# A change to a kernel

A Trainium2 kernel in raw Bass. Each change is traced through the code before it is run; then its result is given, and at the end why.

## The inputs

The reference program's inputs, by name, type and shape:

~~~text
x: float32 [8, 512, 256]
cond_1024: float32 [8, 256]
L0_cond_router_w: float32 [8, 256]
L0_cond_router_t_w: float32 [8, 256]
L0_cond_router_bias: float32 [8]
L0_cond_sw1: float32 [512, 256]
L0_cond_sw3: float32 [512, 256]
L0_cond_sw2: float32 [256, 512]
L0_cond_rw1: float32 [8, 128, 256]
L0_cond_rw2: float32 [8, 256, 128]
L1_cond_W1: float32 [256, 256]
L1_cond_b1: float32 [256]
L1_cond_W2: float32 [256, 256]
L1_cond_b2: float32 [256]
L2_cond_base_up: float32 [256, 256]
L2_cond_base_down: float32 [256, 256]
L2_cond_ln_gamma: float32 [256]
L2_cond_ln_beta: float32 [256]
L2_cond_W1: float32 [256, 256]
L2_cond_bias1: float32 [256]
L2_cond_W2: float32 [256, 8192]
L2_cond_bias2: float32 [8192]
L3_cond_Wxz: float32 [256, 256]
L3_cond_bxz: float32 [256]
L3_cond_Whz: float32 [256, 256]
L3_cond_bhz: float32 [256]
L3_cond_Wxr: float32 [256, 256]
L3_cond_bxr: float32 [256]
L3_cond_Whr: float32 [256, 256]
L3_cond_bhr: float32 [256]
L3_cond_Wxh: float32 [256, 256]
L3_cond_bxh: float32 [256]
L3_cond_Whh: float32 [256, 256]
L3_cond_bhh: float32 [256]
L3_cond_Whq: float32 [256, 256]
L3_cond_bhq: float32 [256]
~~~

## The kernel

This version passes the check below. Parts that the changes do not touch are left out, as marked.

~~~python
from contextlib import ExitStack
import numpy as np
import concourse.bass as bass
from concourse import mybir
ALU = mybir.AluOpType
ACT = mybir.ActivationFunctionType
F32 = mybir.dt.float32
BF16 = mybir.dt.bfloat16
F16 = mybir.dt.float16
U32 = mybir.dt.uint32
AX_X = mybir.AxisListType.X
AX_XY = mybir.AxisListType.XY
P = 128
B, T, D = 8, 512, 256
KC = D // P
TOK = P
STEPS = TOK // B
BLOCKS = T // STEPS
HS = 512
EXPERTS, HR = 8, 128
RANK = 8
BR = B * RANK
ADAPT = 4 * RANK * D
XPARTS = 3
HPARTS = 2
W_TOP, S_TOP = 14, 12
GATE_OPS = 13
Z, R, H = range(3)
EPS_GATE, EPS_LN = 1e-9, 1e-5
LEAST_PEAK = 2.0 ** -40
EXPONENT_BITS = 0x7F800000
def count(m, per, extra=0):
    return m[0] * (2 * per) + ((m[1] + 1) * per + extra)
# ... lines 34 to 39 left out
def build(nc, a, out):
    with ExitStack() as ctx:
        def sb(name, shape, dt=F32):
            return ctx.enter_context(nc.sbuf_tensor(name, shape, dt))
        def ps(name, shape=(P, 512), dt=F32):
            return ctx.enter_context(nc.psum_tensor(name, list(shape), dt))
        def sem(name):
            return ctx.enter_context(nc.semaphore(name))
# ... lines 48 to 56 left out
        l1w2 = sb("l1w2", [P, KC, D])
        l1b = sb("l1b", [P, 2, KC])
# ... lines 59 to 61 left out
        aw2 = sb("aw2", [P, KC, ADAPT])
        lnab = sb("lnab", [P, 3, KC])
        abias = sb("abias", [BR, 4, D])
        wx = sb("wx", [P, 3, KC, D])
        wh = sb("wh", [P, 3, KC, D])
        wrest = sb("wrest", [P, 3, KC, D])
# ... lines 68 to 79 stand in the diff
        condT = cond_tok[:, :, 0:B]
        cond = sb("cond", [B, D])
        tbias = sb("tbias", [P, EXPERTS])
        l1pre = sb("l1pre", [P, KC, B])
        l1sig = sb("l1sig", [P, KC, B])
        l1h = sb("l1h", [P, KC, B])
# ... lines 86 to 92 left out
        wrow = sb("wrow", [B, ADAPT])
        low = sb("low", [BR, 4, D])
        a2b1 = sb("a2b1", [P, 2, KC, BR])
# ... lines 96 to 115 left out
        pe_e = sb("pe_e", [P, 2, 4 * TOK])
        ge = sb("ge", [P, 2, 4 * TOK])
        x1 = sb("x1", [P, KC, TOK])
        x2 = sb("x2", [P, KC, TOK])
        g2 = sb("g2", [P, KC, TOK])
# ... lines 121 to 127 stand in the diff
        rhp = sb("rhp", [P, KC, HPARTS, B], F16)
        peak = sb("peak", [P, 4])
        peak4 = sb("peak4", [4, 1])
        peakd = sb("peakd", [4, 4])
        ones4 = sb("ones4", [4, P])
        power = sb("power", [P, 4])
        inv = sb("inv", [P, 4])
        wscale = sb("wscale", [P, 3])
        sscale = sb("sscale", [P, 1])
        xscale = sb("xscale", [P, 3])
# ... lines 138 to 141 left out
        rg = sb("rg", [P, KC, B])
        zg = sb("zg", [P, KC, B])
        zsum = sb("zsum", [P, KC, B])
        zh = sb("zh", [P, KC, B])
# ... lines 146 to 173 stand in the diff
        split_w, setup_pe, setup_act, setup_dve, wrow_dve, adapt_pe, lowT_pe, ready_dve = (
# ... lines 175 to 191 stand in the diff
                             "rh_low", "zsum_done", "zm_done", "fresh_done", "st_hi", "st_all", "st_low"))
        block = ctx.enter_context(nc.Block())
        def blocks(eng, body):
            body((0, 0), 0, False, True, True)
# ... lines 196 to 204 left out
        def _(sp):
# ... lines 206 to 216 left out
            for k in range(KC):
                sp.dma_start(aw2[:, k], a["aw2"][:, k], max_dma_last_dim=8192).then_inc(ad2_in, 16)
            sp.dma_start(down[:], a["down"]).then_inc(l2_in, 16)
            sp.dma_start(up[:], a["up"]).then_inc(l2_in, 16)
            for g in range(3):
                sp.dma_start(wx[:, g], a["wx"][g]).then_inc(wx_in, 16)
            sp.dma_start(wq[:], a["wq"]).then_inc(wq_in, 16)
            for i in range(4):
                sp.wait_ge(wrow_dve, 4 * (i + 1))
                for b in range(B):
                    src = wrow[b:b + 1, i * RANK * D:(i + 1) * RANK * D].rearrange("b (r d) -> b r d", r=RANK)
                    sp.dma_start(low[b * RANK:(b + 1) * RANK, i, :], src).then_inc(low_in, 16)
        @block.gpsimd
        def _(pool):
            pool.dma_start(xt[:, 0], a["xT"][:, :, 0:TOK]).then_inc(x_in[0], 16)
            pool.dma_start(ident[:], a["ident"]).then_inc(const_in, 16)
            pool.dma_start(iota[:], a["iota"]).then_inc(const_in, 16)
            pool.dma_start(own[:], a["own"]).then_inc(const_in, 16)
            pool.dma_start(rbias[:], a["rbias"].partition_broadcast(P)).then_inc(const_in, 16)
            pool.dma_start(xt[:, 1], a["xT"][:, :, TOK:2 * TOK]).then_inc(x_in[1], 16)
            for g in range(3):
                pool.dma_start(wh[:, g], a["wh"][g]).then_inc(rec_in, 16)
# ... lines 239 to 246 stand in the diff
            pool.wait_ge(setup_dve, 3)
            pool.tensor_tensor(lnv[:, 2:3], lnv[:, 0:1], lnv[:, 1:2], ALU.pow).then_inc(setup_pool, 1)
            def exp_scores(m):
                pool.wait_ge(score_in, count(m, 1))
                pool.tensor_tensor(expn[:], euler[:], score[:], ALU.pow).then_inc(score_exp, 1)
            pool.memset(euler[:], float(np.e)).then_inc(setup_pool, 1)
            pool.wait_ge(setup_pool, 2)
            exp_scores((0, 0))
            pool.wait_ge(scales_done, 1)
            for g in range(3):
                pool.tensor_scalar(wrest[:, g], wh[:, g], wscale[:, g:g + 1], None, ALU.mult).then_inc(split_w, 1)
# ... lines 258 to 263 stand in the diff
            def xcols(m):
                at = token_start(m)
                return at if type(at) is int else pool.snap(at)
            def load_x(at, par):
                pool.dma_start(xt[:, par], a["xT"][:, :, bass.ds(at, TOK)]).then_inc(x_in[par], 16)
            def store(m):
# ... lines 270 to 275 stand in the diff
            def body(m, par, has_y, has_l23, has_l0):
                if has_l0 and not (type(m[0]) is int and m[1] + 3 >= BLOCKS):
                    x_block = xcols(later(m, 3))
                    pool.wait_ge(x1_done, count(later(m, 1), 1))
# ... lines 280 to 288 left out
        def _(pe):
            def mm(o, w, x, start, stop):
                return pe.matmul(o, w, x, start=start, stop=stop, skip_group_check=True)
# ... lines 292 to 296 left out
            def up_chunks(ps_, w, par, chunks, done, last):
# ... lines 298 to 301 left out
                if last:
                    i.then_inc(done, 1)
            def spread_gates(m, ps_, experts, done, last):
                pe.wait_ge(gating, count(m, GATE_OPS))
                for e in experts:
                    i = mm(ps_[:, e % 4 * TOK:(e % 4 + 1) * TOK], comb[:, e:e + 1].to_broadcast([P, P]), ident[:],
                           True, True)
                if last:
                    i.then_inc(done, 1)
            def l0_out(half, kind, chunks, start=False, done=None):
# ... lines 312 to 315 left out
                if done is not None:
                    i.then_inc(done, 1)
            def mid_base(m):
                pe.wait_ge(x2_done, count(m, 1))
# ... lines 320 to 323 left out
            def low_in_rank(w, x, done):
                for k in range(KC):
                    i = mm(low_ps, a2b1[:, w, k], x[:, k], False, k == KC - 1)
                i.then_inc(done, 1)
            def mid_low(m):
                pe.wait_ge(um_done, count(m, 1))
                for half in range(KC):
                    i = mm(mid_ps[:, half], low[:, 3, half * P:(half + 1) * P], um[:], False, True)
                i.then_inc(mid_done, 1)
            def up_base(m):
                pe.wait_ge(g2_done, count(m, 1))
                for half in range(KC):
                    for k in range(KC):
                        mm(mid_ps[:, half], up[:, k, half * P:(half + 1) * P], g2[:, k], half == 0 and k == 0, False)
            def up_low(m):
                pe.wait_ge(vm_done, count(m, 1))
# ... lines 340 to 360 stand in the diff
                        i = mm(p_[:, half], whp[:, wpart, g, k, half * P:(half + 1) * P], view[:, k, part], False,
                               last is not None)
                if last is not None:
# ... lines 364 to 395 stand in the diff
                m1, m2 = later(m, 1), later(m, 2)
                if has_l0:
                    if s == 0:
                        scores(m2, par)
                    if s == 3:
                        up_chunks(A1, sw1, par, (2,), a1_done, False)
                    if s == 6:
                        up_chunks(A3, sw3, par, (3,), a3_done, True)
                    if s == 7:
                        up_chunks(E47, rw1, par, (4,), ex47_done, False)
                    if s == 8:
                        up_chunks(E47, rw1, par, (5,), ex47_done, False)
                    if s == 9:
                        pe.wait_ge(sa_done, count(m2, 1))
                        up_chunks(A1, rw1, par, (0,), ex03_done, False)
# ... lines 411 to 417 stand in the diff
                        l0_out(0, "s", (2, 3))
                    if s == 14:
                        l0_out(1, "s", (2, 3))
                    if s == 15:
                        pe.wait_ge(ge03_done, count(m2, 1))
# ... lines 423 to 432 left out
            def between_steps(m, par, s, has_y, has_l23, has_l0):
                m1, m2 = later(m, 1), later(m, 2)
                q = 1 - par
                if has_l23:
                    if s == 0:
                        mid_base(m1)
                    if s == 3:
# ... lines 440 to 454 stand in the diff
                    if s == 2:
                        up_chunks(A1, sw1, par, (0, 1), a1_done, False)
                    if s == 4:
                        up_chunks(A1, sw1, par, (3,), a1_done, True)
                        up_chunks(A3, sw3, par, (0,), a3_done, False)
                    if s == 5:
                        up_chunks(A3, sw3, par, (1, 2), a3_done, False)
                    if s == 8:
                        up_chunks(E47, rw1, par, (6, 7), ex47_done, True)
# ... lines 464 to 475 stand in the diff
                        pe.wait_ge(ge47_done, count(m2, 1))
                        l0_out(0, "r", (4, 5, 6, 7))
                    if s == 14:
                        l0_out(1, "r", (4, 5, 6, 7))
# ... lines 480 to 500 left out
            pe.wait_ge(ready_dve, 1)
            for k in range(KC):
                i = mm(E47[:, k * B:(k + 1) * B], cn[:, k * P:(k + 1) * P], ident[0:B, 0:B], True, True)
            i.then_inc(setup_pe, 1)
# ... lines 505 to 511 stand in the diff
            pe.wait_ge(ready_dve, 3)
            for half in range(KC):
                for k in range(KC):
                    i = mm(E5[:, half * B:(half + 1) * B], aw1[:, k, half * P:(half + 1) * P], cT[:, k],
                           k == 0, k == KC - 1)
            i.then_inc(setup_pe, 1)
            def l0_whole_a(m, par):
                scores(m, par)
# ... lines 520 to 530 stand in the diff
                l0_out(1, "s", (0, 1, 2, 3))
                pe.wait_ge(ge47_done, count(m, 1))
                l0_out(0, "r", (4, 5, 6, 7))
                l0_out(1, "r", (4, 5, 6, 7))
                pe.wait_ge(ge03_done, count(m, 1))
                l0_out(0, "r", (0, 1, 2, 3))
                l0_out(1, "r", (0, 1, 2, 3), done=l0_done)
# ... lines 538 to 553 stand in the diff
            l0_whole_b((0, 0), 0)
# ... lines 555 to 561 stand in the diff
            m0 = (0, 0)
            pe.wait_ge(l2_in, 32)
            mid_base(m0)
            low_in_rank(0, x2, u_done)
            l0_whole_a((0, 1), 1)
            mid_low(m0)
            up_base(m0)
# ... lines 569 to 583 stand in the diff
            y_out((0, BLOCKS - 1), 1)
        @block.scalar
        def _(act):
            def func(o, i, f, **kw):
                return act.activation(o, i, f, **kw)
            def tanh_a1(m):
                act.wait_ge(a1_done, count(m, 1))
                func(sig1[:], A1[:, :], ACT.Tanh, scale=0.5).then_inc(a1_sig, 1)
            def gelu_experts(m, group, p_, ready, done):
                act.wait_ge(ready, count(m, 1))
                func(pe_e[:, group], p_[:, :], ACT.Gelu).then_inc(done, 1)
# ... lines 595 to 618 stand in the diff
                    if s == 9:
                        gelu_experts(m2, 1, E47, ex47_done, pe47_done)
                    if s == 11:
                        gelu_experts(m2, 0, A1, ex03_done, pe03_done)
            tanh_scale = [act.alloc_register(f"tanh_scale{g}") for g in range(3)]
# ... lines 624 to 635 stand in the diff
            act.wait_ge(setup_pe, 5)
            for half in range(KC):
                i = func(ah[:, half], E5[:, half * B:(half + 1) * B], ACT.Gelu, bias=lnab[:, 2, half:half + 1])
            i.then_inc(setup_act, 1)
            act.wait_ge(setup_dve, 8)
            func(l1sig[:], l1pre[:], ACT.Tanh, scale=0.5).then_inc(setup_act, 1)
            m0, m1 = (0, 0), (0, 1)
            tanh_a1(m0)
            gelu_experts(m0, 1, E47, ex47_done, pe47_done)
            gelu_experts(m0, 0, A1, ex03_done, pe03_done)
# ... lines 646 to 656 stand in the diff
        @block.vector
        def _(dve):
            def add_router_bias(m):
                dve.wait_ge(scores_done, count(m, 1))
                dve.scalar_tensor_tensor(score[:], score_ps, -1.0, tbias[:], ALU.mult, ALU.subtract)\
                   .then_inc(score_in, 1)
            def gate_op(m, k):
                if k == 0:
                    dve.wait_ge(score_exp, count(m, 1))
                    i = dve.tensor_scalar(exp1[:], expn[:], 1.0, None, ALU.add)
                else:
                    dve.wait_ge(gating, count(m, GATE_OPS, k - GATE_OPS))
# ... lines 669 to 697 left out
                i.then_inc(gating, 1)
            def silu_a1(m):
                dve.wait_ge(a1_sig, count(m, 1))
                dve.scalar_tensor_tensor(sa[:], sig1[:], 1.0, A1[:, :], ALU.add, ALU.mult).then_inc(sa_done, 1)
            def times_a3(m):
                dve.wait_ge(a3_done, count(m, 1))
                dve.wait_ge(sa_done, count(m, 1))
                dve.tensor_tensor(gs[:], sa[:], A3[:, :], ALU.mult).then_inc(gs_done, 1)
            def times_gate(m, group, p_, ready, mine, done):
                dve.wait_ge(ready, count(m, 1))
                dve.wait_ge(mine, count(m, 1))
                dve.tensor_tensor(ge[:, group], pe_e[:, group], p_[:, :], ALU.mult).then_inc(done, 1)
            def finish_l0(m, par):
                dve.wait_ge(l0_done, count(m, 1))
                dve.scalar_tensor_tensor(x1[:], l0_ps, 1.0 / 6.0, xt[:, par], ALU.mult, ALU.add).then_inc(x1_done, 1)
            def l1(m):
                dve.wait_ge(x1_done, count(m, 1))
                g = gate2[:].unsqueeze(2).to_broadcast([P, KC, STEPS, B])
                dve.tensor_tensor(x2[:].rearrange("p k (t b) -> p k t b", b=B),
                                  x1[:].rearrange("p k (t b) -> p k t b", b=B), g, ALU.mult).then_inc(x2_done, 1)
            def keep_own(m, dst, ready, done):
                dve.wait_ge(ready, count(m, 1))
                dve.tensor_tensor(dst[:], own[:], low_ps, ALU.mult).then_inc(done, 1)
# ... lines 721 to 734 stand in the diff
                    dve.wait_ge(stored, count(m, 16, -16))
                for half in range(KC):
                    i = dve.scalar_tensor_tensor(osb[:, half], y_ps[:, half], bq[:, half:half + 1], x3[:, par, half],
                                                 ALU.add, ALU.add)
                i.then_inc(out_done, 1)
            def early(m, par, s, has_y, has_l23, has_l0):
                m1, m2 = later(m, 1), later(m, 2)
                q = 1 - par
                if has_l23:
                    if s == 0:
                        finish_l0(m1, q)
                    if s == 2:
                        keep_own(m1, um, u_done, um_done)
                    if s == 5:
# ... lines 749 to 758 stand in the diff
                    if s == 1:
                        add_router_bias(m2)
                    if s == 4:
                        gate_op(m2, 0)
                    if s == 6:
                        silu_a1(m2)
                    if s == 5:
                        gate_op(m2, 2)
                    if s == 7:
                        gate_op(m2, 6)
                    if s == 8:
                        times_a3(m2)
# ... lines 771 to 777 stand in the diff
                m1, m2 = later(m, 1), later(m, 2)
                q = 1 - par
# ... lines 780 to 789 stand in the diff
                            gate_op(m2, k)
            def body(m, par, has_y, has_l23, has_l0):
                for s in range(STEPS):
                    n = step_count(m, s)
                    bp, bs = before(par, s)
                    old = hist[:, bp, :, bs * B:(bs + 1) * B]
                    new = hist[:, par, :, s * B:(s + 1) * B]
                    early(m, par, s, has_y, has_l23, has_l0)
# ... lines 798 to 805 stand in the diff
                    dve.wait_ge(zg_done, n)
                    dve.tensor_scalar(zm[:], zg[:], -1.0, sscale[:], ALU.add, ALU.mult).then_inc(zm_done, 1)
                    dve.wait_ge(zm_done, n)
                    dve.scalar_tensor_tensor(zh[:], zg[:], 1.0, old, ALU.add, ALU.mult)
                    dve.wait_ge(ht_done, n)
                    dve.tensor_tensor(fresh[:], zm[:], ht[:], ALU.mult).then_inc(fresh_done, 1)
# ... lines 812 to 814 left out
                    dve.scalar_tensor_tensor(new, zh[:], 0.5, fresh[:], ALU.mult, ALU.subtract).then_inc(st_all, 1)
                    dve.wait_ge(st_all, n + 1)
                    dve.tensor_tensor(state[:, :, 1], new, state[:, :, 0], ALU.subtract).then_inc(st_low, 1)
            c_ = [0]
            def link(i):
                c_[0] += 1
                i.then_inc(setup_dve, 1)
                dve.wait_ge(setup_dve, c_[0])
# ... lines 823 to 827 left out
            dve.wait_ge(setup_pool, 1)
            dve.tensor_scalar(cn[:], cond[:], meanvar[:, 0:1], lnv[:, 2:3], ALU.subtract, ALU.mult).then_inc(ready_dve, 1)
# ... lines 830 to 837 left out
            dve.scalar_tensor_tensor(l1h[:], l1sig[:], 1.0, l1pre[:], ALU.add, ALU.mult).then_inc(ready_dve, 1)
            dve.wait_ge(setup_pe, 3)
            dve.wait_ge(ad_in, 32)
            for k in range(KC):
                i = dve.tensor_scalar(cT[:, k], E47[:, k * B:(k + 1) * B], lnab[:, 0, k:k + 1], lnab[:, 1, k:k + 1],
                                      ALU.mult, ALU.add)
# ... lines 844 to 856 stand in the diff
                for g in range(3):
                    dve.tensor_reduce(peak[:, g:g + 1], wh[:, g], AX_XY, ALU.max, apply_absolute_value=True)\
                       .then_inc(peaks_dve, 1)
                dve.tensor_reduce(peak[:, 3:4], condT, AX_XY, ALU.max, apply_absolute_value=True).then_inc(peaks_dve, 1)
# ... lines 861 to 871 stand in the diff
                dve.wait_ge(peaks_dve, 9)
                dve.reciprocal(inv[:], power[:]).then_inc(peaks_dve, 1)
                dve.wait_ge(peaks_dve, 10)
                dve.tensor_scalar(wscale[:], inv[:, 0:3], 2.0 ** W_TOP, None, ALU.mult)
                dve.tensor_scalar(sscale[:], inv[:, 3:4], 2.0 ** S_TOP, None, ALU.mult)
                dve.tensor_scalar(qscale[:], power[:, 3:4], 0.5 * 2.0 ** -S_TOP, None, ALU.mult)
                for g, times, half in ((Z, 2.0, 0.5), (R, 2.0, 0.5), (H, 4.0, 1.0)):
                    top = 2.0 ** (W_TOP + S_TOP) * times
                    dve.tensor_scalar(xscale[:, g:g + 1], inv[:, g:g + 1], inv[:, 3:4], top, ALU.mult, ALU.mult)
                    i = dve.tensor_scalar(unscale[:, g:g + 1], power[:, g:g + 1], power[:, 3:4], half / top,
                                          ALU.mult, ALU.mult)
# ... lines 883 to 890 stand in the diff
            def l0_whole_a(m):
                add_router_bias(m)
                gates_whole(m)
# ... lines 894 to 900 stand in the diff
            l0_whole_a(m0)
# ... lines 902 to 908 stand in the diff
            dve.tensor_scalar(state[:, :, 0], condT, sscale2[:], None, ALU.mult).then_inc(st_hi, 1)
            dve.tensor_scalar(last, condT, sscale2[:], None, ALU.mult).then_inc(st_all, 1)
            dve.wait_ge(st_all, 1)
            dve.tensor_tensor(state[:, :, 1], last, state[:, :, 0], ALU.subtract).then_inc(st_low, 1)
            l0_whole_b(m0)
            finish_l0(m0, 0)
            l1(m0)
            dve.wait_ge(low_in, 4 * B * 16)
# ... lines 917 to 932 stand in the diff
def kernel(**inputs):
    import concourse.bacc as _bacc
    from concourse.bass_utils import run_bass_kernel_spmd as _run
    f = {k: np.asarray(v) for k, v in inputs.items()}
    def rows(w):
        return np.ascontiguousarray(w.reshape(-1, P, w.shape[-1]).transpose(1, 0, 2))
    def vec(v):
        return v.reshape(KC, P).T
    g3 = ("z", "r", "h")
    L0, L1, L2, L3 = ("L0_cond_", "L1_cond_", "L2_cond_", "L3_cond_")
    w2 = f[L2 + "W2"].reshape(D, 4, D, RANK).transpose(0, 1, 3, 2).reshape(D, ADAPT)
    tok = np.arange(TOK)
    arrays = {
# ... lines 946 to 953 left out
        "l1b": np.stack([vec(f[L1 + "b1"]), vec(f[L1 + "b2"])], 1),
        "down": rows(f[L2 + "base_down"]), "up": rows(f[L2 + "base_up"].T),
        "aw1": rows(f[L2 + "W1"]), "aw2": rows(w2),
        "lnab": np.stack([vec(f[L2 + n]) for n in ("ln_gamma", "ln_beta", "bias1")], 1),
        "abias": f[L2 + "bias2"].reshape(4, D, RANK).transpose(2, 0, 1),
# ... lines 959 to 966 stand in the diff
        "own": (np.arange(BR)[:, None] // RANK == tok[None] % B).astype(np.float32),
    }
    nc = _bacc.Bacc("TRN2", target_bir_lowering=False, num_devices=1)
# ... lines 970 to 979 left out
~~~

## The check

Each version is built for the chip and then run in the instruction-level simulator with its race detector on. The run must end, and the outputs must be finite and agree with the reference within bounds. A version can fail by a data race, a semaphore race, a deadlock, NaN or inf, wrong values, a read of memory that it has not written, or a refusal by the build. The simulator fills memory that was never written with NaN and refuses most reads of bytes that still belong to an earlier tile.

## Change 1, to the kernel above

~~~diff
--- before.py
+++ after.py
@@ -68,12 +68,10 @@
         whp = sb("whp", [P, HPARTS, 3, KC, D], F16)
         wq = sb("wq", [P, KC, D])
         wqh = sb("wqh", [P, KC, D])
-        bx = sb("bx", [P, 3, KC])
-        bh = sb("bh", [P, 3, KC])
-        bxh = sb("bxh", [P, 3, KC])
+        brow = sb("brow", [XPARTS, 3, D], BF16)
+        ones_row = sb("ones_row", [XPARTS, TOK], BF16)
         bq = sb("bq", [P, KC])
         ident = sb("ident", [P, P])
-        identb = sb("identb", [P, P], BF16)
         iota = sb("iota", [P, EXPERTS])
         own = sb("own", [BR, TOK])
         cond_tok = sb("cond_tok", [P, KC, TOK])
@@ -121,7 +119,10 @@
         um = sb("um", [BR, TOK])
         vm = sb("vm", [BR, TOK])
         x3 = sb("x3", [P, 2, KC, TOK])
-        xp = aw2[:, 0, 0:2 * XPARTS * 3 * KC * TOK].rearrange("p (u a g k t) -> p u a g k t", u=2, a=XPARTS, g=3, k=KC)
+        bx = whp[0:XPARTS, 1].rearrange("p g k d -> p (g k d)").bitcast(F32).rearrange("p (g d) -> p g d", g=3)
+        bh = low[0:XPARTS, 0:3]
+        bpart = ge[0:XPARTS].rearrange("p u c -> p (u c)").bitcast(BF16)[:, 0:2 * 3 * D]\
+            .rearrange("p (u g d) -> p u g d", u=2, g=3)
         hist = aw2[:, 1, 0:2 * KC * TOK].rearrange("p (u k t) -> p u k t", u=2, k=KC)
         state = sb("state", [P, KC, HPARTS, B], F16)
         rh = sb("rh", [P, KC, B])
@@ -146,28 +147,24 @@
         ht = sb("ht", [P, KC, B])
         fresh = sb("fresh", [P, KC, B])
         osb = sb("osb", [P, KC, TOK])
-        xpv = xp.bitcast(BF16)
-        def xp_part(par, part, g, s):
-            return xpv[:, par, part, g, :, 2 * s * B + 1:2 * (s + 1) * B:2]
         def before(par, s):
             return (par, s - 1) if s else (1 - par, STEPS - 1)
-        p_r, p_z, p_h = ps("p_r"), ps("p_z"), ps("p_h")
-        bank = [ps(f"bank{i}") for i in range(5)]
-        A1, A3, E47, D4, E5 = bank
-        pr = p_r[:, 0:KC * B].rearrange("p (k c) -> p k c", k=KC)
-        ph = p_h[:, 0:KC * B].rearrange("p (k c) -> p k c", k=KC)
-        pz = p_z[:, 0:KC * XPARTS * B].rearrange("p (k a c) -> p k a c", k=KC, a=XPARTS)
-        y_ps = D4[:, 0:KC * TOK].rearrange("p (k t) -> p k t", k=KC)
-        score_ps = D4[:, KC * TOK:KC * TOK + EXPERTS]
+        gate_rh = [ps(f"gate_rh{i}") for i in range(2)]
+        gate_z = [ps(f"gate_z{i}") for i in range(2)]
+        rh_ps = [t[:, :].rearrange("p (g k t) -> p g k t", g=2, k=KC) for t in gate_rh]
+        z_ps = [t[:, :].rearrange("p (a k t) -> p a k t", a=HPARTS, k=KC) for t in gate_z]
+        A1, A3, E47, E5 = (ps(f"bank{i}") for i in range(4))
+        spare = (gate_rh[0], gate_z[0], gate_rh[1])
+        y_ps = E47[:, 0:KC * TOK].rearrange("p (k t) -> p k t", k=KC)
+        score_ps = E47[:, KC * TOK:KC * TOK + EXPERTS]
         l0_ps = E5[:, 0:KC * TOK].rearrange("p (k t) -> p k t", k=KC)
         mid_ps = E5[:, 0:KC * TOK].rearrange("p (k t) -> p k t", k=KC)
         low_ps = E5[0:BR, KC * TOK:(KC + 1) * TOK]
-        proj_ps = E5[:, :].rearrange("p (g k t) -> p g k t", g=2, k=KC)
         cond_in, l1_in, ad_in, ad2_in, l0_in, l0r_in, l2_in, rec_in, const_in, wx_in = (
             sem(n) for n in ("cond_in", "l1_in", "ad_in", "ad2_in", "l0_in", "l0r_in", "l2_in", "rec_in",
                              "const_in", "wx_in"))
-        abias_in, bias_in, wq_in, setup_pool, peaks_dve, peaks_pe, scales_done = (
-            sem(n) for n in ("abias_in", "bias_in", "wq_in", "setup_pool", "peaks_dve", "peaks_pe", "scales_done"))
+        abias_in, bias_in, wq_in, wx_scaled, setup_pool, peaks_dve, peaks_pe, scales_done = (
+            sem(n) for n in ("abias_in", "bias_in", "wq_in", "wx_scaled", "setup_pool", "peaks_dve", "peaks_pe", "scales_done"))
         x_in = [sem("x_in0"), sem("x_in1")]
         stored = sem("stored")
         low_in = sem("low_in")
@@ -175,17 +172,13 @@
             sem(n) for n in ("split_w", "setup_pe", "setup_act", "setup_dve", "wrow_dve", "adapt_pe", "lowT_pe",
                              "ready_dve"))
         names = ("scores_done", "a1_done", "a3_done", "ex47_done", "ex03_done", "cb47_done", "cb03_done", "l0_done",
-                 "u_done", "mid_done", "v_done", "l2_done", "projrz_done", "projh_done", "y_done",
-                 "score_exp", "a1_sig", "xprz_done", "xph_done",
-                 "score_in", "gating", "sa_done", "gs_done", "pe47_done", "ge47_done", "pe03_done", "ge03_done",
-                 "x1_done", "x2_done", "um_done", "g2_done", "vm_done", "x3_done", "rz_mid", "rz_low", "h_mid_x",
-                 "h_low_x", "out_done")
+                 "u_done", "mid_done", "v_done", "l2_done", "y_done",
+                 "score_exp", "a1_sig", "score_in", "gating", "sa_done", "gs_done", "pe47_done", "ge47_done", "pe03_done", "ge03_done",
+                 "x1_done", "x2_done", "um_done", "g2_done", "vm_done", "x3_done", "out_done")
         (scores_done, a1_done, a3_done, ex47_done, ex03_done, cb47_done, cb03_done, l0_done,
-         u_done, mid_done, v_done, l2_done, projrz_done, projh_done, y_done,
-         score_exp, a1_sig, xprz_done, xph_done,
-         score_in, gating, sa_done, gs_done, pe47_done, ge47_done, pe03_done, ge03_done,
-         x1_done, x2_done, um_done, g2_done, vm_done, x3_done, rz_mid, rz_low, h_mid_x,
-         h_low_x, out_done) = (sem(n) for n in names)
+         u_done, mid_done, v_done, l2_done, y_done,
+         score_exp, a1_sig, score_in, gating, sa_done, gs_done, pe47_done, ge47_done, pe03_done, ge03_done,
+         x1_done, x2_done, um_done, g2_done, vm_done, x3_done, out_done) = (sem(n) for n in names)
         (r_done, z_done, h_done, rg_done, zg_done, ht_done, rh_hi, rh_all, rh_low, zsum_done, zm_done,
          fresh_done, st_hi, st_all, st_low) = (
             sem(n) for n in ("r_done", "z_done", "h_done", "rg_done", "zg_done", "ht_done", "rh_hi", "rh_all",
@@ -239,8 +232,8 @@
             pool.dma_start(l1w1[:], a["l1w1"]).then_inc(l1_in, 16)
             pool.dma_start(l1w2[:], a["l1w2"]).then_inc(l1_in, 16)
             pool.dma_start(l1b[:], a["l1b"]).then_inc(l1_in, 16)
-            pool.dma_start(bx[:], a["bx"]).then_inc(bias_in, 16)
-            pool.dma_start(bh[:], a["bh"]).then_inc(bias_in, 16)
+            pool.dma_start(bx, a["bx"].partition_broadcast(XPARTS)).then_inc(bias_in, 16)
+            pool.dma_start(bh, a["bh"].partition_broadcast(XPARTS)).then_inc(bias_in, 16)
             pool.dma_start(bq[:], a["bq"]).then_inc(bias_in, 16)
             for b in range(B):
                 pool.dma_start(abias[b * RANK:(b + 1) * RANK], a["abias"]).then_inc(abias_in, 16)
@@ -258,6 +251,7 @@
             pool.wait_ge(split_w, 3)
             pool.tensor_copy(whp[:, 0], wrest[:]).then_inc(split_w, 1)
             pool.wait_ge(split_w, 4)
+            pool.wait_ge(scales_done, 1 + 3 * XPARTS)
             pool.tensor_tensor(whp[:, 1], wrest[:], whp[:, 0], ALU.subtract).then_inc(split_w, 1)
             pool.wait_ge(wq_in, 16)
             pool.tensor_scalar(wqh[:], wq[:], qscale[:], None, ALU.mult).then_inc(split_w, 1)
@@ -270,6 +264,9 @@
                 at = xcols(m)
                 pool.wait_ge(out_done, count(m, 1))
                 pool.dma_start(out[:, :, bass.ds(at, TOK)], osb[:]).then_inc(stored, 16)
+            pool.wait_ge(wx_in, 16 * 3)
+            for g in range(3):
+                pool.tensor_scalar(wx[:, g], wx[:, g], xscale[:, g:g + 1], None, ALU.mult).then_inc(wx_scaled, 1)
             pool.wait_ge(x1_done, 1)
             load_x(2 * TOK, 0)
             exp_scores((0, 1))
@@ -340,21 +337,17 @@
                 for half in range(KC):
                     i = mm(mid_ps[:, half], low[:, 0, half * P:(half + 1) * P], vm[:], False, True)
                 i.then_inc(l2_done, 1)
-            def project(par, slot, g, half, done=None):
+            def project(par, g, half):
+                o = z_ps[par][:, 0, half] if g == Z else rh_ps[par][:, g - 1, half]
+                mm(o, brow[:, g, half * P:(half + 1) * P], ones_row[:], g != H and half == 0, False)
                 for k in range(KC):
-                    i = mm(proj_ps[:, slot, half], wx[:, g, k, half * P:(half + 1) * P], x3[:, par, k],
-                           k == 0, k == KC - 1)
-                if done is not None:
-                    i.then_inc(done, 1)
+                    mm(o, wx[:, g, k, half * P:(half + 1) * P], x3[:, par, k], False, False)
             def y_out(m, par):
                 pe.wait_ge(st_all, step_count(m, STEPS - 1) + 1)
                 for half in range(KC):
                     for k in range(KC):
                         i = mm(y_ps[:, half], wqh[:, k, half * P:(half + 1) * P], hist[:, par, k], k == 0, k == KC - 1)
                 i.then_inc(y_done, 1)
-            def inject(p_, par, g, s, start=True):
-                for part in range(XPARTS):
-                    mm(p_, identb[:], xp_part(par, part, g, s), start and part == 0, False)
             def recur(p_, g, wpart, view, part, last=None):
                 for half in range(KC):
                     for k in range(KC):
@@ -364,32 +357,25 @@
                     i.then_inc(last, 1)
             def step(m, par, s):
                 n = step_count(m, s)
-                if s == 0:
-                    pe.wait_ge(h_low_x, count(m, 1))
-                    pe.wait_ge(rz_low, count(m, 1))
-                    inject(pr, par, R, s)
+                now = slice(s * B, (s + 1) * B)
+                pr = rh_ps[par][:, 0, :, now]
                 pe.wait_ge(st_hi, n)
                 recur(pr, R, 0, state, 0)
                 recur(pr, R, 1, state, 0)
-                inject(ph, par, H, s)
                 pe.wait_ge(st_low, n)
                 recur(pr, R, 0, state, 1, r_done)
-                mm(pz.rearrange("p k a c -> p a k c"), identb[:],
-                   xpv[:, par, :, Z, :, 2 * s * B + 1:2 * (s + 1) * B:2], True, False)
                 for wpart in range(HPARTS):
                     for half in range(KC):
                         for k in range(KC):
-                            i = mm(pz[:, half, 0:HPARTS].rearrange("p a c -> p (a c)"),
-                                   whp[:, wpart, Z, k, half * P:(half + 1) * P],
-                                   state[:, k].rearrange("p a c -> p (a c)"), False, wpart == HPARTS - 1)
+                            i = mm(z_ps[par][:, :, half, now], whp[:, wpart, Z, k, half * P:(half + 1) * P],
+                                   state[:, k], False, wpart == HPARTS - 1)
                 i.then_inc(z_done, 1)
             def step_end(m, par, s):
                 n = step_count(m, s)
+                ph = rh_ps[par][:, 1, :, s * B:(s + 1) * B]
                 pe.wait_ge(rh_hi, n)
                 recur(ph, H, 0, rhp, 0)
                 recur(ph, H, 1, rhp, 0)
-                if s + 1 < STEPS:
-                    inject(pr, par, R, s + 1)
                 pe.wait_ge(rh_low, n)
                 recur(ph, H, 0, rhp, 1, h_done)
             def between_z_h(m, par, s, has_y, has_l23, has_l0):
@@ -411,7 +397,7 @@
                     if s == 10:
                         up_chunks(A1, rw1, par, (1,), ex03_done, False)
                     if s == 11:
-                        spread_gates(m2, D4, (4, 5), cb47_done, False)
+                        spread_gates(m2, E47, (4, 5), cb47_done, False)
                     if s == 12:
                         spread_gates(m2, A3, (2, 3), cb03_done, True)
                     if s == 13:
@@ -440,15 +426,14 @@
                         up_base(m1)
                     if s == 6:
                         pe.wait_ge(x3_done, count(m1, 1))
-                        project(q, 0, R, 0)
-                        project(q, 0, R, 1)
+                        project(q, R, 0)
+                        project(q, R, 1)
                     if s == 7:
-                        project(q, 1, Z, 0)
-                        project(q, 1, Z, 1, projrz_done)
+                        project(q, Z, 0)
+                        project(q, Z, 1)
                     if s == 9:
-                        pe.wait_ge(xprz_done, count(m1, 1))
-                        project(q, 0, H, 0)
-                        project(q, 0, H, 1, projh_done)
+                        project(q, H, 0)
+                        project(q, H, 1)
                 if has_y and s == 1:
                     y_out(later(m, -1), q)
                 if has_l0:
@@ -464,12 +449,10 @@
                     if s == 10:
                         up_chunks(A1, rw1, par, (2, 3), ex03_done, True)
                     if s == 11:
-                        spread_gates(m2, D4, (6, 7), cb47_done, True)
+                        spread_gates(m2, E47, (6, 7), cb47_done, True)
                         pe.wait_ge(gs_done, count(m2, 1))
                         spread_gates(m2, A3, (0, 1), cb03_done, False)
                     if s == 12:
-                        if has_l23:
-                            pe.wait_ge(xph_done, count(m1, 1))
                         l0_out(0, "s", (0, 1), start=True)
                         l0_out(1, "s", (0, 1))
                     if s == 13:
@@ -505,7 +488,7 @@
             pe.wait_ge(ready_dve, 2)
             for half in range(KC):
                 for k in range(KC):
-                    i = mm(D4[:, half * B:(half + 1) * B], l1w2[:, k, half * P:(half + 1) * P], l1h[:, k],
+                    i = mm(gate_rh[1][:, half * B:(half + 1) * B], l1w2[:, k, half * P:(half + 1) * P], l1h[:, k],
                            k == 0, k == KC - 1)
             i.then_inc(setup_pe, 1)
             pe.wait_ge(ad_in, 32)
@@ -520,11 +503,12 @@
                 up_chunks(A1, sw1, par, range(4), a1_done, True)
                 up_chunks(A3, sw3, par, range(4), a3_done, True)
                 pe.wait_ge(l0r_in, 48)
+                pe.wait_ge(score_in, count(m, 1))
                 up_chunks(E47, rw1, par, range(4, 8), ex47_done, True)
                 pe.wait_ge(sa_done, count(m, 1))
                 up_chunks(A1, rw1, par, range(0, 4), ex03_done, True)
             def l0_whole_b(m, par):
-                spread_gates(m, D4, (4, 5, 6, 7), cb47_done, True)
+                spread_gates(m, E47, (4, 5, 6, 7), cb47_done, True)
                 pe.wait_ge(gs_done, count(m, 1))
                 spread_gates(m, A3, (0, 1, 2, 3), cb03_done, True)
                 l0_out(0, "s", (0, 1, 2, 3), start=True)
@@ -538,16 +522,16 @@
             pe.wait_ge(setup_dve, 10)
             l0_whole_a((0, 0), 0)
             pe.wait_ge(peaks_dve, 5)
-            mm(p_r[0:4, 0:P], peak[:], ident[:], True, True).then_inc(peaks_pe, 1)
+            mm(gate_rh[0][0:4, 0:P], peak[:], ident[:], True, True).then_inc(peaks_pe, 1)
             pe.wait_ge(peaks_dve, 7)
-            mm(p_z[:, 0:4], ones4[:], peakd[:], True, True).then_inc(peaks_pe, 1)
+            mm(gate_z[0][:, 0:4], ones4[:], peakd[:], True, True).then_inc(peaks_pe, 1)
             pe.wait_ge(scales_done, 1)
             pe.wait_ge(ad2_in, 32)
             pe.wait_ge(setup_act, 2)
             for c in range(ADAPT // 512):
                 if c >= 3:
                     pe.wait_ge(wrow_dve, c - 2)
-                p_ = (p_r, p_z, p_h)[c % 3]
+                p_ = spare[c % 3]
                 for k in range(KC):
                     i = mm(p_[0:B, :], ah[:, k], aw2[:, k, c * 512:(c + 1) * 512], k == 0, k == KC - 1)
                 i.then_inc(adapt_pe, 1)
@@ -555,7 +539,7 @@
             pe.wait_ge(ready_dve, 4)
             for i_, src in enumerate((2, 1)):
                 for k in range(KC):
-                    i = mm(p_r[:, (i_ * KC + k) * BR:(i_ * KC + k + 1) * BR], low[:, src, k * P:(k + 1) * P],
+                    i = mm(gate_rh[0][:, (i_ * KC + k) * BR:(i_ * KC + k + 1) * BR], low[:, src, k * P:(k + 1) * P],
                            ident[0:BR, 0:BR], True, True)
             i.then_inc(lowT_pe, 1)
             pe.wait_ge(ready_dve, 5)
@@ -569,15 +553,11 @@
             low_in_rank(1, g2, v_done)
             up_low(m0)
             pe.wait_ge(x3_done, 1)
-            pe.wait_ge(wx_in, 16 * 3)
-            project(0, 0, R, 0)
-            project(0, 0, R, 1)
-            project(0, 1, Z, 0)
-            project(0, 1, Z, 1, projrz_done)
-            pe.wait_ge(xprz_done, 1)
-            project(0, 0, H, 0)
-            project(0, 0, H, 1, projh_done)
-            pe.wait_ge(xph_done, 1)
+            pe.wait_ge(wx_scaled, 3)
+            pe.wait_ge(scales_done, 1 + 3 * XPARTS)
+            for g in (R, Z, H):
+                for half in range(KC):
+                    project(0, g, half)
             l0_whole_b((0, 1), 1)
             pe.wait_ge(split_w, 6)
             blocks(pe, body)
@@ -595,24 +575,12 @@
             def gelu_mid(m):
                 act.wait_ge(mid_done, count(m, 1))
                 func(g2[:], mid_ps, ACT.Gelu).then_inc(g2_done, 1)
-            def evacuate(m, par, slot, g, ready, done=None):
-                act.wait_ge(ready, count(m, 1))
-                for half in range(KC):
-                    i = func(xp[:, par, 0, g, half], proj_ps[:, slot, half], ACT.Identity, bias=bxh[:, g, half:half + 1],
-                             scale=xscale[:, g:g + 1])
-                if done is not None:
-                    i.then_inc(done, 1)
             def after(m, par, s, has_y, has_l23, has_l0):
                 m1, m2 = later(m, 1), later(m, 2)
                 q = 1 - par
                 if has_l23:
                     if s == 2:
                         gelu_mid(m1)
-                    if s == 8:
-                        evacuate(m1, q, 0, R, projrz_done)
-                        evacuate(m1, q, 1, Z, projrz_done, xprz_done)
-                    if s == 10:
-                        evacuate(m1, q, 0, H, projh_done, xph_done)
                 if has_l0:
                     if s == 5:
                         tanh_a1(m2)
@@ -624,12 +592,13 @@
             def body(m, par, has_y, has_l23, has_l0):
                 for s in range(STEPS):
                     n = step_count(m, s)
+                    now = slice(s * B, (s + 1) * B)
                     act.wait_ge(r_done, n)
-                    func(rg[:], pr, ACT.Tanh, scale=tanh_scale[R]).then_inc(rg_done, 1)
+                    func(rg[:], rh_ps[par][:, 0, :, now], ACT.Tanh, scale=tanh_scale[R]).then_inc(rg_done, 1)
                     act.wait_ge(zsum_done, n)
                     func(zg[:], zsum[:], ACT.Tanh, scale=tanh_scale[Z]).then_inc(zg_done, 1)
                     act.wait_ge(h_done, n)
-                    func(ht[:], ph, ACT.Tanh, scale=tanh_scale[H]).then_inc(ht_done, 1)
+                    func(ht[:], rh_ps[par][:, 1, :, now], ACT.Tanh, scale=tanh_scale[H]).then_inc(ht_done, 1)
                     after(m, par, s, has_y, has_l23, has_l0)
             act.wait_ge(setup_dve, 6)
             func(l1sig[:], l1pre[:], ACT.Tanh, scale=0.5).then_inc(setup_act, 1)
@@ -646,11 +615,8 @@
             tanh_a1(m1)
             gelu_mid(m0)
             gelu_experts(m1, 1, E47, ex47_done, pe47_done)
+            gelu_experts(m1, 0, A1, ex03_done, pe03_done)
             act.wait_ge(scales_done, 1)
-            evacuate(m0, 0, 0, R, projrz_done)
-            evacuate(m0, 0, 1, Z, projrz_done, xprz_done)
-            evacuate(m0, 0, 0, H, projh_done, xph_done)
-            gelu_experts(m1, 0, A1, ex03_done, pe03_done)
             for g in (Z, R, H):
                 act.reg_load(tanh_scale[g], unscale[0:1, g:g + 1].bitcast(U32))
             blocks(act, body)
@@ -721,14 +687,6 @@
             def finish_l2(m, par):
                 dve.wait_ge(l2_done, count(m, 1))
                 dve.scalar_tensor_tensor(x3[:, par], x2[:], 2.0, mid_ps, ALU.mult, ALU.add).then_inc(x3_done, 1)
-            def split(par, part, gates, waits, done):
-                for q, v in waits:
-                    dve.wait_ge(q, v)
-                a_, b_ = gates
-                hi = xpv[:, par, part - 1, a_:b_].rearrange("p g k (t two) -> p (g k) t two", two=2)[:, :, :, 1]
-                src = xp[:, par, part - 1, a_:b_].rearrange("p g k t -> p (g k) t")
-                dst = xp[:, par, part, a_:b_].rearrange("p g k t -> p (g k) t")
-                dve.tensor_tensor(dst, src, hi, ALU.subtract).then_inc(done, 1)
             def y_add(m, par):
                 dve.wait_ge(y_done, count(m, 1))
                 if not (type(m[0]) is int and m[1] == 0):
@@ -749,10 +707,6 @@
                         keep_own(m1, vm, v_done, vm_done)
                     if s == 6:
                         finish_l2(m1, q)
-                    if s == 9:
-                        split(q, 1, (Z, H), [(xprz_done, count(m1, 1))], rz_mid)
-                    if s == 11:
-                        split(q, 2, (Z, H), [(rz_mid, count(m1, 1))], rz_low)
                 if has_y and s == 2:
                     y_add(later(m, -1), q)
                 if has_l0:
@@ -771,7 +725,7 @@
                     if s == 10:
                         gate_op(m2, 11)
                     if s == 12:
-                        times_gate(m2, 1, D4, cb47_done, pe47_done, ge47_done)
+                        times_gate(m2, 1, E47, cb47_done, pe47_done, ge47_done)
                     if s == 14:
                         times_gate(m2, 0, A3, cb03_done, pe03_done, ge03_done)
             def late(m, par, s, has_y, has_l23, has_l0):
@@ -780,10 +734,6 @@
                 if has_l23:
                     if s == 0:
                         l1(m1)
-                    if s == 13:
-                        split(q, 1, (H, H + 1), [(xph_done, count(m1, 1))], h_mid_x)
-                    if s == 14:
-                        split(q, 2, (H, H + 1), [(h_mid_x, count(m1, 1))], h_low_x)
                 if has_l0:
                     for at, k in ((4, 1), (5, 3), (6, 4), (6, 5), (7, 7), (8, 8), (9, 9), (9, 10), (10, 12)):
                         if s == at:
@@ -798,8 +748,9 @@
                     dve.wait_ge(rg_done, n)
                     dve.scalar_tensor_tensor(rhp[:, :, 0], rg[:], 1.0, old, ALU.add, ALU.mult).then_inc(rh_hi, 1)
                     dve.scalar_tensor_tensor(rh[:], rg[:], 1.0, old, ALU.add, ALU.mult).then_inc(rh_all, 1)
+                    z_now = z_ps[par][:, :, :, s * B:(s + 1) * B]
                     dve.wait_ge(z_done, n)
-                    dve.tensor_reduce(zsum[:], pz.rearrange("p k a c -> p k c a"), AX_X, ALU.add).then_inc(zsum_done, 1)
+                    dve.tensor_reduce(zsum[:], z_now.rearrange("p a k c -> p k c a"), AX_X, ALU.add).then_inc(zsum_done, 1)
                     dve.wait_ge(rh_all, n)
                     dve.tensor_tensor(rhp[:, :, 1], rh[:], rhp[:, :, 0], ALU.subtract).then_inc(rh_low, 1)
                     late(m, par, s, has_y, has_l23, has_l0)
@@ -844,13 +795,13 @@
             i.then_inc(ready_dve, 1)
             dve.wait_ge(setup_pe, 4)
             for half in range(KC):
-                link(dve.tensor_scalar(l1pre[:, half], D4[:, half * B:(half + 1) * B], 0.5, l1b[:, 1, half:half + 1],
+                link(dve.tensor_scalar(l1pre[:, half], gate_rh[1][:, half * B:(half + 1) * B], 0.5, l1b[:, 1, half:half + 1],
                                        ALU.mult, ALU.add))
             dve.wait_ge(setup_act, 3)
             link(dve.tensor_scalar(gate2[:], l1sig[:], 0.5, 2.5, ALU.mult, ALU.add))
             dve.wait_ge(bias_in, 16 * 3)
-            dve.tensor_copy(identb[:], ident[:])
-            link(dve.tensor_tensor(bxh[:], bx[:], bh[:], ALU.add))
+            dve.memset(ones_row[:], 1.0)
+            link(dve.tensor_tensor(bx, bx, bh, ALU.add))
             def find_scales():
                 dve.memset(ones4[:], 1.0)
                 dve.wait_ge(rec_in, 48)
@@ -861,11 +812,11 @@
                 dve.wait_ge(peaks_dve, 4)
                 dve.tensor_scalar(peak[:, 3:4], peak[:, 3:4], 1.0, None, ALU.max).then_inc(peaks_dve, 1)
                 dve.wait_ge(peaks_pe, 1)
-                dve.tensor_reduce(peak4[:], p_r[0:4, 0:P], AX_X, ALU.max).then_inc(peaks_dve, 1)
+                dve.tensor_reduce(peak4[:], gate_rh[0][0:4, 0:P], AX_X, ALU.max).then_inc(peaks_dve, 1)
                 dve.wait_ge(peaks_dve, 6)
                 dve.tensor_scalar(peakd[:], ident[0:4, 0:4], peak4[:], None, ALU.mult).then_inc(peaks_dve, 1)
                 dve.wait_ge(peaks_pe, 2)
-                dve.tensor_scalar(inv[:], p_z[:, 0:4], LEAST_PEAK, None, ALU.max).then_inc(peaks_dve, 1)
+                dve.tensor_scalar(inv[:], gate_z[0][:, 0:4], LEAST_PEAK, None, ALU.max).then_inc(peaks_dve, 1)
                 dve.wait_ge(peaks_dve, 8)
                 dve.tensor_scalar(power[:].bitcast(U32), inv[:].bitcast(U32), EXPONENT_BITS, None, ALU.bitwise_and)\
                    .then_inc(peaks_dve, 1)
@@ -883,8 +834,20 @@
                 i.then_inc(peaks_dve, 1)
                 dve.wait_ge(peaks_dve, 11)
                 for g in range(3):
-                    i = dve.tensor_scalar(bxh[:, g], bxh[:, g], xscale[:, g:g + 1], None, ALU.mult)
+                    i = dve.tensor_scalar(bx[:, g], bx[:, g], xscale[0:XPARTS, g:g + 1], None, ALU.mult)
                 i.then_inc(scales_done, 1)
+                rows = ident[0:XPARTS]
+                for part in range(XPARTS):
+                    dve.wait_ge(scales_done, 1 + 3 * part)
+                    dve.tensor_copy(bpart[:, part % 2], bx).then_inc(scales_done, 1)
+                    dve.wait_ge(scales_done, 2 + 3 * part)
+                    dve.tensor_tensor(bx, bx, bpart[:, part % 2], ALU.subtract).then_inc(scales_done, 1)
+                    if part == 0:
+                        i = dve.tensor_scalar(brow[:], bpart[:, 0], rows[:, 0:1], None, ALU.mult)
+                    else:
+                        i = dve.scalar_tensor_tensor(brow[:], bpart[:, part % 2], rows[:, part:part + 1], brow[:],
+                                                     ALU.mult, ALU.add)
+                    i.then_inc(scales_done, 1)
             def gates_whole(m):
                 for k in range(GATE_OPS):
                     gate_op(m, k)
@@ -894,7 +857,7 @@
                 silu_a1(m)
                 times_a3(m)
             def l0_whole_b(m):
-                times_gate(m, 1, D4, cb47_done, pe47_done, ge47_done)
+                times_gate(m, 1, E47, cb47_done, pe47_done, ge47_done)
                 times_gate(m, 0, A3, cb03_done, pe03_done, ge03_done)
             m0, m1 = (0, 0), (0, 1)
             dve.wait_ge(const_in, 64)
@@ -902,7 +865,7 @@
             find_scales()
             for c in range(ADAPT // 512):
                 dve.wait_ge(adapt_pe, c + 1)
-                dve.tensor_copy(wrow[:, c * 512:(c + 1) * 512], (p_r, p_z, p_h)[c % 3][0:B, :]).then_inc(wrow_dve, 1)
+                dve.tensor_copy(wrow[:, c * 512:(c + 1) * 512], spare[c % 3][0:B, :]).then_inc(wrow_dve, 1)
             dve.tensor_scalar(sscale2[:], sscale[:], 2.0, None, ALU.mult).then_inc(peaks_dve, 1)
             dve.wait_ge(peaks_dve, 12)
             last = hist[:, 1, :, (STEPS - 1) * B:STEPS * B]
@@ -917,16 +880,12 @@
             dve.wait_ge(abias_in, 16 * B)
             dve.tensor_tensor(low[:], low[:], abias[:], ALU.add).then_inc(ready_dve, 1)
             dve.wait_ge(lowT_pe, 1)
-            dve.tensor_copy(a2b1[:], p_r[:, 0:2 * KC * BR].rearrange("p (i k c) -> p i k c", i=2, k=KC))\
+            dve.tensor_copy(a2b1[:], gate_rh[0][:, 0:2 * KC * BR].rearrange("p (i k c) -> p i k c", i=2, k=KC))\
                .then_inc(ready_dve, 1)
             keep_own(m0, um, u_done, um_done)
             l0_whole_a(m1)
             keep_own(m0, vm, v_done, vm_done)
             finish_l2(m0, 0)
-            split(0, 1, (Z, H), [(xprz_done, 1)], rz_mid)
-            split(0, 2, (Z, H), [(rz_mid, 1)], rz_low)
-            split(0, 1, (H, H + 1), [(xph_done, 1)], h_mid_x)
-            split(0, 2, (H, H + 1), [(h_mid_x, 1)], h_low_x)
             l0_whole_b(m1)
             blocks(dve, body)
             y_add((0, BLOCKS - 1), 1)
@@ -959,8 +918,8 @@
         "wx": np.stack([rows(f[L3 + "Wx" + g].T) for g in g3]),
         "wh": np.stack([rows(f[L3 + "Wh" + g].T) for g in g3]),
         "wq": rows(f[L3 + "Whq"].T),
-        "bx": np.stack([vec(f[L3 + "bx" + g]) for g in g3], 1),
-        "bh": np.stack([vec(f[L3 + "bh" + g]) for g in g3], 1),
+        "bx": np.stack([f[L3 + "bx" + g] for g in g3]),
+        "bh": np.stack([f[L3 + "bh" + g] for g in g3]),
         "bq": vec(f[L3 + "bhq"]),
         "ident": np.eye(P, dtype=np.float32),
         "iota": np.tile(np.arange(EXPERTS, dtype=np.float32), (P, 1)),
~~~

### Trace

1. Hunks in order.
 - Buffers: `bx`, `bh`, `bxh` and `identb` go as allocations. `brow` and `ones_row` (BF16, 3 partitions) arrive. `bx` becomes a view of `whp[0:3, 1]`, `bh` of `low[0:3, 0:3]`, and `bpart` of `ge[0:3]`. `xp` goes.
 - PSUM: `gate_rh` x2, `gate_z` x2, A1, A3, E47 and E5. D4 goes; `y_ps`, `score_ps` and the spread of gates 4..7 move to E47.
 - Semaphores: `projrz_done`, `projh_done`, `xprz_done`, `xph_done` and the split ones go; `wx_scaled` arrives, and `scales_done` counts to 10.
 - Pool: bias DMAs broadcast to 3 partitions, a wait for `scales_done` 10 before `whp[:, 1]`, and `wx` scaled in place.
 - PE: `project` writes the gate banks; `inject` goes; step and step_end address column slices; D4 becomes E47 in `spread_gates`; `l0_whole_a` gains a `score_in` wait; setup matmuls use `spare`; waits on `xprz_done` and `xph_done` go.
 - ACT: `evacuate` goes; `gelu_experts(m1, 0, ...)` moves up.
 - DVE: `split` goes, `find_scales` builds `brow`, and times_gate reads E47.
 - Host: `bx`, `bh` are [3, 256].

2. Bank count and sizes. 2+2+4 = 8 banks, which is all of PSUM. `rh_ps` is 2x2x128 = 512 fp32, exactly one bank; `z_ps` likewise. E47 holds `y_ps` 0..255 and scores 256..263, or four experts of 128. Everything fits its bank.

3. Accumulation bits. `project(par, R, 0)` starts with start True and clears the whole `gate_rh[par]` bank. R half 1 and both H halves start with False onto clear bits, so they overwrite and then add. R comes before H in both the prologue (R, Z, H) and the body (s=6, s=9). Z half 0 clears `gate_z[par]`. Part 1 of `z_ps` is never projected, so its first recurrent matmul overwrites and the rest add. The sum over `a` then gives x plus both state parts. The Trainium skill's PSUM page gives this element-by-element rule. The values come out right.

4. Gate banks against readers. In step s, ACT reads `rh_ps[par][:, 0]` after `r_done`, while PE works in `gate_z[par]`. PE returns to `gate_rh[par]` after `rh_hi` n, which DVE raises after `rg_done` n. ACT's read of the H half ends with `ht_done`, which DVE needs before `fresh` and `st_hi` n+1. PE waits for that before the next R. DVE's read of `z_now` precedes `zsum_done`, hence `zg`, `zm` and the next state. Projections for the next block go to bank q, whose readers ended in the previous block. This closes.

5. Bias aliases. `bx`: 3*256*4 = 3072 bytes; one part of `whp` is 3*2*256*2 = 3072 bytes. Pool overwrites it only after `scales_done` 1+9 = 10. The count is 1 for the scaled bias, then 3 for each of three parts: 10. `bh` is read by `link(... bx, bx, bh ...)`, before any `wrow_dve` increment on the same DVE queue, and the DMAs into `low` wait for `wrow_dve` 4. `bpart` needs 1536 BF16 elements of the 2048 in `ge`, and `times_gate` comes later on DVE.

6. The `brow` loop, part 0: wait 1, copy (2); wait 2, subtract (3); multiply by ident column 0 (4). Part 1: wait 4, copy (5); wait 5, subtract (6); add into `brow` (7). Part 2: waits 7 and 8, ends at 10. Row p ends with part p only, and K=3 against ones sums the three. PE waits for 10. Every read after write has a wait. `ident[0:3]` and `xscale[0:3]` start at partition 0.

7. `wx` scaling: Pool has already waited for `scales_done` 1, so `xscale` exists; it waits for `wx_in` 48, and PE waits for `wx_scaled` 3. Pool needs nothing of block 1 before this, so no cycle appears. `exp_scores((0, 1))` follows; DVE's gates for (0,1) wait for it, and PE has `project` after `x3_done`, which Pool does not wait on.

8. Setup banks: `gate_rh[1]` holds the l1 result, read by DVE before `setup_dve` 10. The adapt chunks reuse `spare[c % 3]` after `wrow_dve` c-2. `a2b1` reads `gate_rh[0]` before `ready_dve` 5. The projections come after all of these.

9. E47 in the body. s=0 scores; DVE reads at s=1; `y_out` at s=1 follows as it did in D4; `y_add` at s=2; experts from s=7. ACT's GELU of E47 stands in `after` at s=9. PE's `spread_gates(m2, E47, (4, 5), ...)` is at s=11. PE's step 11 waits for `st_hi`, which needs ACT's `ht_done` of step 10, queued behind the GELU; ScalarE's queue is strict FIFO. Ordered.

10. E47 in the prologue. Is the same GELU read ordered before the gates overwrite its input? For m=(0,0), PE issues `up_chunks(E47, rw1, par, range(4, 8), ex47_done, True)`. ACT runs `act.wait_ge(ready, ...)` and `func(pe_e[:, group], p_[:, :], ACT.Gelu)` with `pe47_done`. PE later runs `spread_gates(m, E47, (4, 5, 6, 7), cb47_done, True)`, whose only wait is `gating` 13.

11. The waits of PE between the two are: `sa_done` 1, `peaks_dve` 5 and 7, `scales_done` 1, `ad2_in` 32, `setup_act` 2, `wrow_dve` up to 13, `gating` 13. `sa_done` reaches ACT only through `a1_sig`, from `tanh_a1(m0)`, queued before the GELU. `setup_act` is earlier still. `gating` goes through Pool's `exp_scores` and DVE; parts of `gate_op` are left out, but its printed entry waits are `score_exp` and `gating`. `peaks_dve`, `scales_done` and `wrow_dve` come from DVE work that waits on no later ACT result in the printed lines. DVE's own wait for `pe47_done` in `times_gate` comes after `cb47_done`, which PE raises after the overwrite. Nothing orders ACT's read before PE's write. Before the change the gates went to D4, so this pair did not exist.

12. The second trip, m=(0,1). ACT's order is `tanh_a1(m1)`, `gelu_mid(m0)`, `gelu_experts(m1, 1, E47, ...)`. PE waits for `sa_done` 2, `um_done`, `g2_done` (before the GELU), `vm_done`, `x3_done`, `wx_scaled`, `scales_done` 10 and `gating` 26. None comes from behind that GELU. The removed `pe.wait_ge(xph_done, 1)` did come from behind it, since `evacuate` stood after it. So here too PE's matmul into E47 is unordered with ACT's read of the same bytes and bank. The PSUM page requires a semaphore between engines by bank and quadrant.

13. The other prologue uses of E47. `scores((0,1))` follows the `ge47_done` wait, so DVE has read the gates. The experts wait for `score_in`, so the scores have been read. Removing `xph_done` at s=12 is harmless for E5: `finish_l2` at s=6 is its last reader. SBUF growth is about 1.4 KiB (1536+256 added, 328 removed); the total cannot be formed.

14. Weighing. Values, counts and aliases hold, and no wait cycle appears. The missing order is on E47: the matmuls of `l0_whole_b` overwrite what ACT's GELU reads, for (0,0) and again for (0,1). In time the GELU may well finish first, especially for (0,0) with sixteen adapt chunks between, but a race detector judges by semaphores. The forecast is a data race on E47 in the prologue.

Verdict before the run: it fails with a data race (chance of passing: 15 in 100).

### Result

The version failed with a data race.

~~~text
PsumBankConflict: PSUM bank conflict (core 0): PE WRITE(bank2) and the earlier Activation READ(bank2) both use PSUM bank 6, partitions 0-31, and nothing orders them: the earlier instruction is Activation instruction #6 and engine PE is only synchronized with Activation instructions through #5.
Prior Instruction I-4583 : ACT Activation wait:S[ex47_done]>=1 out=[dt.float32@pe_e_set+512:[[1024, 128], [1, 512]]] in=[dt.float32@bank2_set:[[512, 128], [1, 512]], 0, 1, 0] func=ActivationFunctionType.Gelu  update:S[pe47_done]++1
Current Instruction I-337 :  PE Matmult wait:S[gating]>=13 out=[dt.float32@bank2_set:[[512, 128], [1, 128]]] in=[dt.float32@ident_set:[[128, 128], [1, 128]], dt.float32@comb_set+4:[[8, 128], [0, 128]]] start_tensor_calc=True stop_tensor_calc=True tile_size=(128, 128) tile_position=(0, 0) 
~~~

## Trying a fix

Steps 10 and 11 found it: Activation instruction #6 is the GELU reading `bank2`, which is `E47`; the PE matmul waits only for `gating` 13 and is synchronized through #5. Step 12 names its twin for (0, 1). PE must wait for `pe47_done` in `l0_whole_b`, which serves both trips.

~~~diff
--- before.py
+++ after.py
@@ -509,4 +509,5 @@
                 up_chunks(A1, rw1, par, range(0, 4), ex03_done, True)
             def l0_whole_b(m, par):
+                pe.wait_ge(pe47_done, count(m, 1))
                 spread_gates(m, E47, (4, 5, 6, 7), cb47_done, True)
                 pe.wait_ge(gs_done, count(m, 1))
~~~

The wait asks for 1, then 2, which the two prologue GELUs raise. ACT needs only `ex47_done`, `a1_done` and `mid_done` before them, all raised by PE earlier, so no cycle arises. A later increment comes after the counted ones on ACT. No space changes. The body already orders its E47 uses. The remaining risk is a fault the early stop hid, in the column slices of the gate banks, the bias views or the numbers. Chance of passing: 85 in 100.

The patched version passed the check.

The run confirms that the wait orders both prologue writes to `E47`; the patched version was not run on a chip. It cures the fault and keeps the whole change. The forecast's "ACT needs only" is false: `act.wait_ge(setup_dve, 8)`, `setup_pe` 5 and `ex03_done` also come first, all raised before PE's new wait.

## Why change 1 failed

The deciding rule is the Trainium skill's PSUM page: guard two engines by bank and quadrant with a semaphore. Before the change the gates went to D4, which they shared with the scores and `y_ps` but which this GELU never reads, so the pair needed no order. On a chip an overlap would raise a collision error and could give the GELU wrong data.

The trace in hindsight. Steps 10 and 11 decided it and hold. The result settles the doubt in step 11 about the left-out `gate_op` lines: they bring no order past the tanh. The same gap for `(0, 1)`, step 12, was never reached by the failing run; the patched version closes it with the same line, at count 2. Step 9 takes the order of scores and `y_out` in E47 partly from D4's use, and the patched version keeps that code.

To carry over. When a change merges two PSUM banks into one, list every access to the surviving bank, reads and writes. For each pair from different engines that shares a quadrant, find a wait that the earlier access's completion feeds, directly or through other waits, in the prologue as well as in the loop body. Where the change also deletes waits, check what else they ordered.
